# A change to a kernel

A Trainium2 kernel in Tile. Each change is traced through the code before it is run; then its result is given, and at the end why.

## The inputs

From the reference program:

~~~python
kernel_name = 'mk_sandwich_d1_jaxref_r4_72d827'
_drawn_inputs = setup_inputs
def setup_inputs(seed: int=0):
    np.random.seed(seed)
    _w = jnp.asarray
    def _L0_attn_setup():
        import jax, jax.numpy as jnp
        import numpy as np
        D_MODEL = 256
        NUM_HEADS = 16
        D_H = D_MODEL // NUM_HEADS
        BATCH, SEQ = (4, 512)
        key = jax.random.key(seed)
        kx, kq, kk, kv, ko = jax.random.split(key, 5)
        sigma = (2.0 / (D_MODEL + D_MODEL)) ** 0.5
        def trunc(k):
            return jax.random.truncated_normal(k, -3.0, 3.0, (D_MODEL, D_MODEL), dtype=jnp.float32) * sigma
        return {'x': jax.random.normal(kx, (BATCH, SEQ, D_MODEL), dtype=jnp.float32), 'Wq': trunc(kq), 'Wk': trunc(kk), 'Wv': trunc(kv), 'Wo': trunc(ko)}
    _L0_attn_in = _L0_attn_setup()
    def _L0_ffn_setup():
        import jax, jax.numpy as jnp
        import numpy as np
        ALPHA = 1.702
        LIMIT = 7.0
        TOP_K = 2
        key = jax.random.key(seed)
        ks = jax.random.split(key, 4)
        B, S, H, E, I = (2, 256, 256, 8, 512)
        return {'hidden_states': jax.random.normal(ks[0], (B, S, H), jnp.float32), 'router_weight': jax.random.normal(ks[1], (E, H), jnp.float32), 'router_bias': jnp.zeros((E,), jnp.float32), 'gate_up_proj': jax.random.normal(ks[2], (E, H, 2 * I), jnp.float32) * 0.02, 'gate_up_bias': jnp.zeros((E, 2 * I), jnp.float32), 'down_proj': jax.random.normal(ks[3], (E, I, H), jnp.float32) * 0.02, 'down_bias': jnp.zeros((E, H), jnp.float32)}
    _L0_ffn_in = _L0_ffn_setup()
    _d = {'L0_attn_x': _L0_attn_in['x'], 'L0_attn_Wq': _L0_attn_in['Wq'], 'L0_attn_Wk': _L0_attn_in['Wk'], 'L0_attn_Wv': _L0_attn_in['Wv'], 'L0_attn_Wo': _L0_attn_in['Wo'], 'L0_ffn_router_weight': _L0_ffn_in['router_weight'], 'L0_ffn_router_bias': _L0_ffn_in['router_bias'], 'L0_ffn_gate_up_proj': _L0_ffn_in['gate_up_proj'], 'L0_ffn_gate_up_bias': _L0_ffn_in['gate_up_bias'], 'L0_ffn_down_proj': _L0_ffn_in['down_proj'], 'L0_ffn_down_bias': _L0_ffn_in['down_bias']}
    _x0 = _d['L0_attn_x']
    _d['L0_attn_x'] = jax.random.normal(jax.random.fold_in(jax.random.key(seed), 1), (8, 1024, 256), dtype=_x0.dtype)
    del _x0
    return _d
def setup_inputs(seed=0):
    import zlib
    import numpy as np
    out = dict(_drawn_inputs(seed))
    spreads = {'L0_ffn_router_bias': (0.0, 0.486),
     'L0_ffn_gate_up_bias': (0.0, 0.1),
     'L0_ffn_down_bias': (0.0, 0.1)}
    factors = {}
    for name, (base, spread) in spreads.items():
        noise = np.random.default_rng([zlib.crc32(name.encode()), seed]).standard_normal(out[name].shape)
        drawn = base * np.exp(spread * noise) if base else spread * noise
        out[name] = jnp.asarray(drawn.astype(out[name].dtype))
    for name, factor in factors.items():
        out[name] = (out[name] * factor).astype(out[name].dtype)
    return out
~~~

## The kernel

This version passes the check below. Parts that the changes do not touch are left out, as marked.

~~~python
import itertools
from collections import deque
from contextlib import ExitStack
import concourse.bass as bass
import concourse.tile as tile
from concourse import mybir
from concourse.bass import ds, ts
from concourse.masks import make_identity
from concourse._compat import with_exitstack
F32 = mybir.dt.float32
AF = mybir.ActivationFunctionType
ALU = mybir.AluOpType
AX = mybir.AxisListType
PSUM = bass.MemoryType.PSUM
P = 128
EPS = 1e-5
NEG = -3.0e38
ALPHA = 1.702
LIMIT = 7.0
def lockstep(*gens):
    live = list(gens)
    while live:
        for g in list(live):
            if next(g, "end") == "end":
                live.remove(g)
# ... lines 26 to 41 left out
):
    nc = tc.nc
    B, S, D = x.shape
    H = 16
    DH = D // H
    HS = 32
    HG = P // HS
    NG = H // HG
    VS = DH + 1
    KT = D // P
    NB = S // P
    QC = 512
    NC = S // QC
    E = router_w.shape[0]
    FF = down.shape[1]
    FT = FF // P
    TB = 512
    NT = B * S // TB
    NTB = TB // P
    I32 = mybir.dt.int32
    TOPK = 2
    TS = 256
    TN = TS // P
    R = B * S + TS
    ROWS = E * R + TS
    NTILES = (B * S * TOPK - E) // TS + E
    const = ctx.enter_context(tc.tile_pool(name="const", bufs=1))
    small = ctx.enter_context(tc.tile_pool(name="small", bufs=4))
    dram = ctx.enter_context(tc.tile_pool(name="dram", bufs=1, space=bass.MemoryType.DRAM))
    x1_dram = [
        dram.tile([P, NTB, D], F32, tag=f"x1d{t}", name=f"x1d{t}") for t in range(NT)
    ]
    xs_dram = dram.tile([ROWS, D], F32, name="xsd")
    ys_dram = dram.tile([NTILES * TS, D], F32, name="ysd")
    bias_dram = dram.tile([E, P, 2 * FT + D], F32, name="biasd")
    x_t = x.rearrange("b (t n p) d -> (b t) p n d", p=P, n=NTB)
    out_t = out.rearrange("b (t n p) d -> (b t) p n d", p=P, n=NTB)
    ident = const.tile([P, P], F32, name="ident")
    make_identity(nc, ident)
    nhalf = const.tile([P, NTB], F32, name="nhalf")
    nc.gpsimd.memset(nhalf, -0.5)
    cmask = const.tile([P, QC], F32, name="cmask")
# ... lines 84 to 88 left out
    lower = const.tile([P, NTB, E, E], F32, name="lower")
# ... lines 90 to 94 left out
    upper = const.tile([P, NTB, E, E], F32, name="upper")
# ... lines 96 to 100 left out
    before = const.tile([P, P], F32, name="before")
# ... lines 102 to 106 left out
    ones = const.tile([P, P], F32, name="ones")
    nc.gpsimd.memset(ones, 1.0)
    region = const.tile([P, NTB, E], F32, name="region")
# ... lines 110 to 113 left out
    zeros = const.tile([P, TN, D], F32, name="zeros")
    nc.gpsimd.memset(zeros, 0.0)
    wT = {
        name: const.tile([P, KT, D], F32, name=f"w{name}T") for name in ("q", "k", "v", "o")
    }
    rwT = const.tile([P, KT, E], F32, name="rwT")
    rbias = const.tile([P, NTB, E], F32, name="rbias")
    slots = const.tile([P, NT, TOPK, NTB], I32, name="slots")
    is_r = const.tile([P, NT, TOPK, NTB, E], F32, name="is_r")
    chosen_w = const.tile([P, NT, TOPK, NTB], F32, name="chosen_w")
    count = const.tile([P, E], F32, name="count")
    nc.gpsimd.memset(count, 0.0)
    attn = ExitStack()
    xp = attn.enter_context(tc.tile_pool(name="xload", bufs=2))
    def load_x(b):
        xt = xp.tile([P, NB, D], F32, tag="x", name=f"x_{b}")
        for t in range(NB // NTB):
            nc.sync.dma_start(out=xt[:, ts(t, NTB), :], in_=x_t[b * (NB // NTB) + t])
        return xt
    xs = {0: load_x(0)}
    with tc.tile_pool(name="wprep", bufs=2) as wp, tc.tile_pool(
        name="wprep_ps", bufs=2, space=PSUM
    ) as wps:
        for name, w in (("q", wq), ("k", wk), ("v", wv), ("o", wo)):
            wr = wp.tile([P, KT, D], F32, tag="wr")
            nc.sync.dma_start(out=wr, in_=w.rearrange("(t p) i -> p t i", p=P))
            for kt in range(KT):
                ps = wps.tile([P, KT, P], F32, tag="wps")
# ... lines 142 to 148 left out
        rwr = wp.tile([E, D], F32, tag="rwr")
        nc.sync.dma_start(out=rwr, in_=router_w)
        ps = wps.tile([P, KT, E], F32, tag="wps")
        for kt in range(KT):
            nc.tensor.transpose(ps[:, kt, :], rwr[:, ts(kt, P)], ident[:E, :E])
        nc.vector.tensor_copy(rwT, ps)
        gubr = wp.tile([E * 2 * FT, P], F32, tag="gubr")
        nc.sync.dma_start(out=gubr, in_=gate_up_b.rearrange("e (c p) -> (e c) p", p=P))
        ps = wps.tile([P, E * 2 * FT], F32, tag="wps")
        nc.tensor.transpose(ps, gubr, ident[: E * 2 * FT, : E * 2 * FT])
        bias = wp.tile([P, E, 2 * FT + D], F32, tag="bias")
# ... lines 160 to 170 left out
    def ln_stats(src, nb):
        st = small.tile([P, NTB, 6], F32, tag="st", name="st")
        mv = small.tile([P, NTB, 2], F32, tag="mv", name="mv")
        for n in range(nb):
            nc.vector.bn_stats(st[:, n, :], src[:, n, :])
            nc.vector.bn_aggr(mv[:, n, :], st[:, n, :])
        ve = small.tile([P, NTB], F32, tag="ve", name="ve")
        nc.vector.tensor_scalar(
            ve[:, :nb], mv[:, :nb, 1:2].rearrange("p n c -> p (n c)"), EPS, None, ALU.add
        )
        rstd = small.tile([P, NTB], F32, tag="rstd", name="rstd")
        nc.gpsimd.tensor_tensor(rstd[:, :nb], ve[:, :nb], nhalf[:, :nb], ALU.pow)
        return mv, rstd
    def ln_apply(dst, src, mv, rstd, n):
        nc.vector.tensor_scalar(
            dst, src, mv[:, n, 0:1], rstd[:, n : n + 1], ALU.subtract, ALU.mult
        )
    with attn:
        ap1 = attn.enter_context(tc.tile_pool(name="attn1", bufs=1))
        ap2 = attn.enter_context(tc.tile_pool(name="attn2", bufs=2))
        ptp = attn.enter_context(tc.tile_pool(name="pt", bufs=3))
        ps_a = attn.enter_context(tc.tile_pool(name="ps_a", bufs=3, space=PSUM))
        ps_b = attn.enter_context(tc.tile_pool(name="ps_b", bufs=3, space=PSUM))
        ps_v = attn.enter_context(tc.tile_pool(name="ps_v", bufs=1, space=PSUM))
        ps_m = attn.enter_context(tc.tile_pool(name="ps_m", bufs=1, space=PSUM))
        NU = 3
        vps, qPs, kPs = [], [], []
        uns, xnTs = {}, {}
        for i in range(2):
            vp = ap1.tile([P, NB, H * VS + HS - VS], F32, name=f"vpad{i}")
            nc.gpsimd.memset(vp, 1.0)
            vps.append(vp)
        for i in range(NU):
            qPs.append(ap1.tile([P, S], F32, name=f"qP{i}"))
            kp = ap1.tile([P, S], F32, name=f"kP{i}")
            nc.gpsimd.memset(kp, 1.0)
            kPs.append(kp)
        def prep(b):
            xt = xs[b]
            xnT = ap1.tile([P, KT, S], F32, tag="xnT", name=f"xnT_{b}")
            xnTs[b] = xnT
            for t in range(NB // NTB):
                mv, rstd = ln_stats(xt[:, ts(t, NTB), :], NTB)
                yield
                xn = ap2.tile([P, NTB, D], F32, tag="xn", name=f"xn_{b}_{t}")
                for n in range(NTB):
                    ln_apply(xn[:, n, :], xt[:, t * NTB + n, :], mv, rstd, n)
                yield
                for kt in range(KT):
                    ps = ps_m.tile([P, NTB, P], F32, tag="m", name=f"xps_{b}_{t}_{kt}")
                    for n in range(NTB):
                        nc.tensor.transpose(ps[:, n, :], xn[:, n, ts(kt, P)], ident)
                    nc.scalar.copy(xnT[:, kt, ts(t, TB)], ps.rearrange("p n c -> p (n c)"))
                    yield
            for n2 in range(NB // 2):
                ps = ps_m.tile([P, 2, D], F32, tag="m", name=f"vps_{b}_{n2}")
                for k in range(2):
                    for kt in range(KT):
                        nc.tensor.matmul(
                            ps[:, k, :], lhsT=xnT[:, kt, ts(2 * n2 + k, P)], rhs=wT["v"][:, kt, :],
                            start=(kt == 0), stop=(kt == KT - 1),
                        )
                nc.scalar.copy(
                    vps[b % 2][:, ts(n2, 2), : H * VS].rearrange(
                        "p n (h c) -> p n h c", c=VS
                    )[:, :, :, :DH],
                    ps.rearrange("p n (h d) -> p n h d", d=DH),
                )
                yield
        def project(b):
            for g2 in range(NG // 2):
                for name in ("q", "k"):
                    un = ap1.tile([P, S], F32, tag=f"un{name}{g2}", name=f"un{name}_{b}_{g2}")
                    uns[b, g2, name] = un
                    for c in range(NC):
                        ps = ps_m.tile([P, QC], F32, tag="m", name=f"pj{name}_{b}_{g2}_{c}")
                        for kt in range(KT):
                            nc.tensor.matmul(
                                ps, lhsT=wT[name][:, kt, ts(g2, P)], rhs=xnTs[b][:, kt, ts(c, QC)],
                                start=(kt == 0), stop=(kt == KT - 1),
                            )
                        nc.scalar.copy(un[:, ts(c, QC)], ps)
                        yield
        def spread(u):
            b, g = divmod(u, NG)
            for name, dsts in (("q", qPs), ("k", kPs)):
                for hh in range(HG):
                    nc.sync.dma_start(
                        out=dsts[u % NU][ds(hh * HS, DH), :],
                        in_=uns[b, g // 2, name][ds((g % 2 * HG + hh) * DH, DH), :],
                    )
        A_TILES, B_TILES = [], []
# ... lines 263 to 267 left out
        def maxima_tiles(u):
            b, g = divmod(u, NG)
            qP, kP = qPs[u % NU], kPs[u % NU]
            mx = ap2.tile([P, HG, NB, NC], F32, tag="mx", name=f"mx_{u}")
            nc.gpsimd.memset(mx, NEG)
            def rows(c):
                n = QC // P
                nm = ap2.tile([P, HG, n], F32, tag="nm", name=f"nm_{u}_{c}")
                nc.vector.tensor_reduce(nm, mx[:, :, ts(c, n), :], AX.X, ALU.max, negate=True)
                yield
                ps = ps_m.tile([HG * n, P], F32, tag="m", name=f"nmps_{u}_{c}")
                nc.tensor.transpose(ps, nm.rearrange("p h i -> p (h i)"), ident)
                nmT = ap2.tile([HG * n, P], F32, tag="nmT", name=f"nmT_{u}_{c}")
                nc.vector.tensor_copy(nmT, ps)
                for hh in range(HG):
                    nc.sync.dma_start(
                        out=qP[hh * HS + DH : hh * HS + DH + 1, ts(c, QC)].rearrange(
                            "o (i q) -> o i q", q=P
                        ),
                        in_=nmT[ts(hh, n), :],
                    )
                yield
            left = {c: sum(i * P // QC == c for i, _, _ in A_TILES) for c in range(NC)}
            def head(k, hh):
                i, c, w = A_TILES[k]
                r = ds(hh * HS, DH)
                ps = ps_a.tile([P, QC], F32, tag="a", name=f"sa_{u}_{k}_{hh}")
                def scores():
                    nc.tensor.matmul(
                        ps[:, :w], lhsT=qP[r, ts(i, P)], rhs=kP[r, ds(c * QC, w)],
                        start=True, stop=True,
                    )
                def reduce():
                    m = mx[:, hh, i, c : c + 1]
                    if c == i * P // QC:
                        nc.vector.tensor_tensor_reduce(
                            out=ps[:, :w], in0=ps[:, :w], in1=cmask[:, QC - w :],
                            scale=1.0, scalar=NEG, op0=ALU.add, op1=ALU.max, accum_out=m,
                        )
                    else:
                        nc.vector.tensor_reduce(m, ps[:, :w], AX.X, ALU.max)
                return scores, reduce
            def done(k):
                c = A_TILES[k][0] * P // QC
                left[c] -= 1
                if not left[c]:
                    back.appendleft(rows(c))
            return head, done
        def values_tiles(u):
            b, g = divmod(u, NG)
            qP, kP, vp = qPs[u % NU], kPs[u % NU], vps[b % 2]
            state = {}
            def head(k, hh):
                c, j, off = B_TILES[k]
                if k not in state:
                    state[k] = ptp.tile([P, HG, QC], F32, tag="pT", name=f"pT_{u}_{k}")
                pT = state[k]
                r = ds(hh * HS, VS)
                ps = ps_b.tile([P, QC], F32, tag="b", name=f"sb_{u}_{k}_{hh}")
                def scores():
                    nc.tensor.matmul(
                        ps[:, off:], lhsT=kP[r, ts(j, P)], rhs=qP[r, ds(c * QC + off, QC - off)],
                        start=True, stop=True,
                    )
                def exps():
                    nc.scalar.activation(pT[:, hh, off:], ps[:, off:], AF.Exp)
                return scores, exps
            def masked(k):
                c, j, off = B_TILES[k]
                if j * P >= c * QC:
                    d = state[k][:, :, off : off + P]
                    nc.gpsimd.affine_select(
                        out=d, in_=d, compare_op=ALU.is_ge, fill=0.0,
                        base=0, pattern=[[0, HG], [1, P]], channel_multiplier=-1,
                    )
            def weighted(k):
                c, j, off = B_TILES[k]
                last = j == (c + 1) * QC // P - 1
                if j == 0:
                    state["av"] = ps_v.tile([P, QC], F32, tag="v", name=f"av_{u}_{c}")
                av, pT = state["av"], state.pop(k)
                for hh in range(HG):
                    nc.tensor.matmul(
                        av[ds(hh * HS, HS), off:],
                        lhsT=vp[:, j, ds((g * HG + hh) * VS, HS)],
                        rhs=pT[:, hh, off:],
                        start=(j == 0), stop=last,
                    )
                if last:
                    avs = ap2.tile([P, QC], F32, tag="avs", name=f"avs_{u}_{c}")
                    nc.scalar.copy(avs, av)
                    back.appendleft(normalize(u, c, avs))
            return head, masked, weighted
        a_toks = {}
        def normalize(u, c, avs):
            b, g = divmod(u, NG)
            n = QC // P
            if (b, c) not in a_toks:
                a_toks[b, c] = ap2.tile([P, n, H, DH], F32, tag=f"atok{c}", name=f"atok_{b}_{c}")
            a = a_toks[b, c]
            ps = ps_m.tile([P, n, P], F32, tag="m", name=f"avt_{u}_{c}")
            for i in range(n):
                nc.tensor.transpose(ps[:, i, :], avs[:, ts(i, P)], ident)
            ph = ps.rearrange("p i (h r) -> p i h r", r=HS)
            rec = ap2.tile([P, n, HG], F32, tag="rec", name=f"rec_{u}_{c}")
            nc.vector.reciprocal(rec, ph[:, :, :, DH : DH + 1].rearrange("p i h o -> p i (h o)"))
            nc.vector.tensor_tensor(
                a[:, :, ts(g, HG), :], ph[:, :, :, :DH],
                rec.unsqueeze(3).to_broadcast([P, n, HG, DH]), ALU.mult,
            )
            if g == NG - 1:
                back.appendleft(finish(b, c))
            yield
        def finish(b, c):
            a = a_toks.pop((b, c)).rearrange("p n h d -> p n (h d)")
            aT = ap2.tile([P, KT, QC], F32, tag="aT", name=f"aT_{b}_{c}")
            for kt in range(KT):
                ps = ps_m.tile([P, NTB, P], F32, tag="m", name=f"aps_{b}_{c}_{kt}")
                for n in range(NTB):
                    nc.tensor.transpose(ps[:, n, :], a[:, n, ts(kt, P)], ident)
                nc.scalar.copy(aT[:, kt, :], ps.rearrange("p n q -> p (n q)"))
                yield
            y = ap2.tile([P, NTB, D], F32, tag="y", name=f"y_{b}_{c}")
            for n2 in range(NTB // 2):
                ps = ps_m.tile([P, 2, D], F32, tag="m", name=f"yps_{b}_{c}_{n2}")
                for k in range(2):
                    for kt in range(KT):
                        nc.tensor.matmul(
                            ps[:, k, :], lhsT=aT[:, kt, ts(n2 * 2 + k, P)], rhs=wT["o"][:, kt, :],
                            start=(kt == 0), stop=(kt == KT - 1),
                        )
                nc.scalar.copy(y[:, ts(n2, 2), :], ps)
                yield
            mv, rstd = ln_stats(y, NTB)
            yield
            for n in range(NTB):
                ln_apply(y[:, n, :], y[:, n, :], mv, rstd, n)
            nc.gpsimd.tensor_tensor(y, y, xs[b][:, ts(c, NTB), :], ALU.add)
            nc.sync.dma_start(out=x1_dram[b * NC + c], in_=y)
            back.appendleft(route(b * NC + c, y))
            yield
        def route(t, x1):
            mv, rstd = ln_stats(x1, NTB)
            yield
            xn = ap2.tile([P, NTB, D], F32, tag="xn2", name=f"xn2_{t}")
            for n in range(NTB):
                ln_apply(xn[:, n, :], x1[:, n, :], mv, rstd, n)
            yield
            xT = ap1.tile([P, KT, TB], F32, tag="xT", name=f"xT_{t}")
            for kt in range(KT):
                ps = ps_m.tile([P, NTB, P], F32, tag="m", name=f"x2ps_{t}_{kt}")
                for n in range(NTB):
                    nc.tensor.transpose(ps[:, n, :], xn[:, n, ts(kt, P)], ident)
                nc.scalar.copy(xT[:, kt, :], ps.rearrange("p n c -> p (n c)"))
                yield
            lps = ps_m.tile([P, NTB, E], F32, tag="m", name=f"lps_{t}")
            for n in range(NTB):
                for kt in range(KT):
                    nc.tensor.matmul(
                        lps[:, n, :], lhsT=xT[:, kt, ts(n, P)], rhs=rwT[:, kt, :],
                        start=(kt == 0), stop=(kt == KT - 1),
                    )
            lg = ap2.tile([P, NTB, E], F32, tag="lg", name=f"lg_{t}")
            nc.vector.tensor_tensor(lg, lps, rbias, ALU.add)
            mx = small.tile([P, NTB], F32, tag="lmx", name="lmx")
            nc.vector.tensor_reduce(mx, lg, AX.X, ALU.max)
# ... lines 434 to 436 left out
            sc = ap2.tile([P, NTB, E], F32, tag="sc", name=f"sc_{t}")
# ... lines 438 to 440 left out
            yield
            sm = small.tile([P, NTB], F32, tag="lsm", name="lsm")
            nc.vector.tensor_reduce(sm, sc, AX.X, ALU.add)
            nc.vector.reciprocal(sm, sm)
            nc.vector.tensor_tensor(
                sc, sc, sm.unsqueeze(2).to_broadcast([P, NTB, E]), ALU.mult
            )
            rank = ap2.tile([P, NTB, E], F32, tag="rank", name=f"rank_{t}")
            s_j = sc.unsqueeze(2).to_broadcast([P, NTB, E, E])
            s_e = sc.unsqueeze(3).to_broadcast([P, NTB, E, E])
            gt = ap1.tile([P, NTB, E, E], F32, tag="gt", name=f"gt_{t}")
            ge = ap1.tile([P, NTB, E, E], F32, tag="ge", name=f"ge_{t}")
            nc.vector.tensor_tensor(gt, s_j, s_e, ALU.is_gt)
            nc.vector.tensor_tensor(ge, s_j, s_e, ALU.is_ge)
            nc.vector.tensor_tensor(gt, gt, upper, ALU.mult)
            nc.vector.tensor_tensor(ge, ge, lower, ALU.mult)
            nc.vector.tensor_tensor(ge, ge, gt, ALU.add)
            nc.vector.tensor_reduce(rank, ge, AX.X, ALU.add)
            yield
            chosen = ap2.tile([P, NTB, E], F32, tag="chosen", name=f"chosen_{t}")
            for r in range(TOPK):
                nc.vector.tensor_scalar(is_r[:, t, r], rank, float(r), None, ALU.is_equal)
            nc.vector.tensor_scalar(chosen, rank, float(TOPK), None, ALU.is_lt)
            cps = ps_m.tile([P, 2, NTB, E], F32, tag="m", name=f"cps_{t}")
            for k, m in enumerate((before, ones)):
                nc.tensor.matmul(
                    cps[:, k].rearrange("p n e -> p (n e)"), lhsT=m,
                    rhs=chosen.rearrange("p n e -> p (n e)"), start=True, stop=True,
                )
            slot = ap2.tile([P, NTB, E], F32, tag="slot", name=f"slot_{t}")
            nc.vector.tensor_tensor(slot, cps[:, 0], region, ALU.add)
            for n in range(NTB):
                nc.vector.tensor_tensor(slot[:, n, :], slot[:, n, :], count, ALU.add)
                nc.vector.tensor_tensor(count, count, cps[:, 1, n, :], ALU.add)
            yield
            for of, dst in ((slot, slots), (sc, chosen_w)):
                pick = ap2.tile([P, TOPK, NTB, E], F32, tag="pick", name=f"pick_{t}")
# ... lines 478 to 480 left out
                if dst is slots:
                    sf = ap2.tile([P, TOPK, NTB], F32, tag="sf", name=f"sf_{t}")
                    nc.vector.tensor_reduce(sf, pick, AX.X, ALU.add)
                    nc.vector.tensor_copy(slots[:, t], sf)
                else:
                    nc.vector.tensor_reduce(chosen_w[:, t], pick, AX.X, ALU.add)
            for n in range(NTB):
                for r in range(TOPK):
                    nc.gpsimd.indirect_dma_start(
                        out=xs_dram[:, :],
                        out_offset=bass.IndirectOffsetOnAxis(ap=slots[:, t, r, n : n + 1], axis=0),
                        in_=xn[:, n, :], in_offset=None,
                    )
                    yield
        back = deque()
        def pump(n):
            while n and back:
                job = back[0]
                if next(job, "end") == "end":
                    back.remove(job)
                else:
                    n -= 1
        K = len(A_TILES)
        DELAY = 2
        for _ in itertools.chain(prep(0), project(0)):
            pass
        spread(0)
        second, late = None, deque()
        for u in range(B * NG + 1):
            first = None
            if u < B * NG:
                b, g = divmod(u, NG)
                if b + 1 < B:
                    if g == 2:
                        while back:
                            pump(1)
                        xs[b + 1] = load_x(b + 1)
                        back.append(prep(b + 1))
                    if g == 3:
                        while back:
                            pump(1)
                        back.append(project(b + 1))
                if g < NG - 1:
                    spread(u + 1)
                first = maxima_tiles(u)
            for k in range(K):
                for pair in range(2):
                    heads = []
                    for i in range(2):
                        if first:
                            heads.append(first[0](k, 2 * pair + i))
                        if second:
                            heads.append(second[0](k, 2 * (1 - pair) + i))
                    for scores, _ in reversed(heads):
                        scores()
                    for _, use in heads:
                        use()
                    if not pair and (len(late) > DELAY - 1 or (late and not second)):
                        f, kk = late.popleft()
                        f(kk)
                if first:
                    first[1](k)
                if second:
                    second[1](k)
                    late.append((second[2], k))
                pump(2 if back and len(back) > 2 else 1)
            if u < B * NG and g == NG - 1 and b + 1 < B:
                while back:
                    pump(1)
                spread(u + 1)
            second = values_tiles(u) if first else None
        while late:
            f, kk = late.popleft()
            f(kk)
        while back:
            pump(1)
    m1 = ctx.enter_context(tc.tile_pool(name="moe1", bufs=1))
    m2 = ctx.enter_context(tc.tile_pool(name="moe2", bufs=2))
    m3 = ctx.enter_context(tc.tile_pool(name="moe3", bufs=3))
    ps_gu = ctx.enter_context(tc.tile_pool(name="ps_gu", bufs=4, space=PSUM))
    ps_dn = ctx.enter_context(tc.tile_pool(name="ps_dn", bufs=2, space=PSUM))
    ps_x = ctx.enter_context(tc.tile_pool(name="ps_x", bufs=2, space=PSUM))
    cnt = m1.tile([P, E], I32, name="cnt")
    nc.vector.tensor_scalar(cnt, count, float(TS - 1), None, ALU.add)
    nc.vector.tensor_scalar(cnt, cnt, TS.bit_length() - 1, None, ALU.logical_shift_right)
    ntile = m1.tile([P, E], F32, name="ntile")
    nc.vector.tensor_copy(ntile, cnt)
    ends = m1.tile([P, E], F32, name="ends")
# ... lines 569 to 573 left out
    step = m1.tile([P, E], F32, name="step")
    nc.vector.tensor_scalar(step, ntile, float(-TS), float(R), ALU.mult, ALU.add)
    itile = m1.tile([P, NTILES, E], F32, name="itile")
# ... lines 577 to 580 left out
    past = m1.tile([P, NTILES, E], F32, name="past")
# ... lines 582 to 584 left out
    tab = m1.tile([P, 2, NTILES], F32, name="tab")
# ... lines 586 to 595 left out
    itab = m1.tile([P, 2, NTILES], I32, name="itab")
    nc.vector.tensor_copy(itab, tab)
    shift = m1.tile([P, E], F32, name="shift")
# ... lines 599 to 602 left out
    moved = m1.tile([P, nr, E], F32, name="moved")
# ... lines 604 to 607 left out
    places = m1.tile([P, nr], F32, name="places")
# ... lines 609 to 612 left out
    yslots = m1.tile([P, NT, TOPK, NTB], I32, name="yslots")
    nc.vector.tensor_copy(yslots.rearrange("p t r n -> p (t r n)"), places)
    tail = m1.tile([P, E], F32, name="tail")
    nc.vector.tensor_tensor(tail, count, region[:, 0, :], ALU.add)
    itail = m1.tile([P, E], I32, name="itail")
    nc.vector.tensor_copy(itail, tail)
    def loaded(ap, most):
        return nc.values_load(
            ap, engines=[mybir.EngineType.SP], min_val=0, max_val=most,
            skip_runtime_bounds_check_because="tables made on the chip from counts of tokens",
        )
    def rows(dram_tile, at):
        return dram_tile[ds(at, TS), :].rearrange("(n p) d -> p n d", p=P)
    nc.sync.dma_start(out=rows(xs_dram, E * R), in_=zeros)
    for e in range(E):
        at = loaded(itail[0:1, e : e + 1], E * R)
        nc.sync.dma_start(out=rows(xs_dram, at), in_=zeros)
    def load_tile(i):
        e = loaded(itab[0:1, 0, i : i + 1], E - 1)
        at = loaded(itab[0:1, 1, i : i + 1], E * R)
        xs_sb = m3.tile([P, TN, D], F32, tag="xs", name=f"xs_{i}")
        nc.sync.dma_start(out=xs_sb, in_=rows(xs_dram, at))
        wg = m3.tile([P, KT, 2 * FF], F32, tag="wg", name=f"wg_{i}")
# ... lines 636 to 638 left out
        bs = m3.tile([P, 2 * FT + D], F32, tag="bs", name=f"bs_{i}")
# ... lines 640 to 642 left out
        wd = m3.tile([P, FT, D], F32, tag="wd", name=f"wd_{i}")
# ... lines 644 to 647 left out
    def turned(i, xs_sb):
        ps = ps_x.tile([P, KT, TS], F32, tag="x", name=f"xtps_{i}")
        for kt in range(KT):
            for n in range(TN):
                nc.tensor.transpose(ps[:, kt, ts(n, P)], xs_sb[:, n, ts(kt, P)], ident)
        xT = m2.tile([P, KT, TS], F32, tag="xsT", name=f"xsT_{i}")
        nc.scalar.copy(xT, ps)
        return xT
    def hidden(i, xT, wg, bs, act):
        for f in range(FT):
            ps = ps_gu.tile([P, 2, TS], F32, tag="gu", name=f"gu_{i}_{f}")
# ... lines 659 to 666 left out
            gt = m3.tile([P, TS], F32, tag="gate", name=f"gate_{i}_{f}")
# ... lines 668 to 670 left out
            sg = m3.tile([P, TS], F32, tag="sig", name=f"sig_{i}_{f}")
            nc.scalar.activation(sg, gt, AF.Sigmoid, scale=ALPHA)
            up = m3.tile([P, TS], F32, tag="up", name=f"up_{i}_{f}")
# ... lines 674 to 681 left out
    def lower_half(i, act, wd, bs):
        ps = ps_dn.tile([P, TN, D], F32, tag="dn", name=f"dn_{i}")
# ... lines 684 to 690 left out
        y = m2.tile([P, TN, D], F32, tag="ys", name=f"ys_{i}")
# ... lines 692 to 696 left out
    AHEAD = 2
# ... lines 698 to 700 left out
    for i in range(NTILES):
        if i + AHEAD < NTILES:
            loads[i + AHEAD] = load_tile(i + AHEAD)
        _, wg, bs, wd = loads.pop(i)
        act = m2.tile([P, FT, TS], F32, tag="act", name=f"act_{i}")
# ... lines 706 to 713 left out
    def load_both(t):
        x1 = m3.tile([P, NTB, D], F32, tag="x1", name=f"x1_{t}")
        nc.sync.dma_start(out=x1, in_=x1_dram[t])
        yy = m3.tile([P, TOPK, NTB, D], F32, tag="yy", name=f"yy_{t}")
        for n in range(NTB):
            for r in range(TOPK):
                nc.gpsimd.indirect_dma_start(
                    out=yy[:, r, n, :], out_offset=None, in_=ys_dram[:, :],
                    in_offset=bass.IndirectOffsetOnAxis(ap=yslots[:, t, r, n : n + 1], axis=0),
                )
        return x1, yy
    both = {t: load_both(t) for t in range(2)}
    for t in range(NT):
        if t + 2 < NT:
            both[t + 2] = load_both(t + 2)
        x1, yy = both.pop(t)
        acc = m2.tile([P, NTB, D], F32, tag="acc", name=f"acc_{t}")
# ... lines 731 to 738 left out
        mv, rstd = ln_stats(acc, NTB)
        for n in range(NTB):
            ln_apply(acc[:, n, :], acc[:, n, :], mv, rstd, n)
        o = m2.tile([P, NTB, D], F32, tag="o", name=f"o_{t}")
        nc.gpsimd.tensor_tensor(o, acc, x1, ALU.add)
        nc.sync.dma_start(out=out_t[t], in_=o)
_INS = [
# ... lines 746 to 749 left out
_OUTS = [((8, 1024, 256), "float32")]
def kernel(**inputs):
# ... lines 752 to 758 left out
    for name in _INS:
        a = _np.ascontiguousarray(inputs[name])
        arrays[f"in_{name}_dram"] = a
        args.append(
            nc.dram_tensor(
# ... lines 764 to 766 left out
    for i, (shape, dtype) in enumerate(_OUTS):
        dt = _mybir.dt.from_np(_np.dtype(dtype))
        args.append(nc.dram_tensor(f"out_{i}_dram", shape, dt, kind="ExternalOutput").ap())
# ... lines 770 to 775 left out
~~~

## The check

Each version is built for the chip and then run in the instruction-level simulator with its race detector on. The run must end, and the outputs must be finite and agree with the reference within bounds. A version can fail by a data race, a semaphore race, a deadlock, NaN or inf, wrong values, a read of memory that it has not written, or a refusal by the build. The simulator fills memory that was never written with NaN and refuses most reads of bytes that still belong to an earlier tile. Tile gives a tile its slot at its first write; tiles of one tag take their slots in the order in which the code first writes them, while other ready work may be reordered; a deadlock over slots is found when the kernel is built. The race detector takes semaphore waits and drains, with what follows from them, as order. Queue order serves between TensorE's matmuls and transposes, except in the row-tile case below; on another engine it does not order a compute instruction's write after an earlier compute instruction's read, whatever the distance. It also counts as data races, when nothing orders them, two engines on one PSUM bank and 32-partition quadrant, reads included; two matmuls from different row tiles of one tiling mode into one bank and quadrant; and two Pool instructions in which different Q7 cores both read or both write the same 16 partitions, the cores being counted from each operand's start partition. A wait on an engine's compute instruction covers its earlier compute instructions. Most reads of SBUF or PSUM bytes last written under another tensor's name are refused, padding included.

## Change 1, to the kernel above

~~~diff
--- before.py
+++ after.py
@@ -124,7 +124,7 @@
     count = const.tile([P, E], F32, name="count")
     nc.gpsimd.memset(count, 0.0)
     attn = ExitStack()
-    xp = attn.enter_context(tc.tile_pool(name="xload", bufs=2))
+    xp = attn.enter_context(tc.tile_pool(name="xload", bufs=3))
     def load_x(b):
         xt = xp.tile([P, NB, D], F32, tag="x", name=f"x_{b}")
         for t in range(NB // NTB):
@@ -168,19 +168,28 @@
         nc.sync.dma_start(out=bias_dram.rearrange("e p c -> p e c"), in_=bias)
         for n in range(NTB):
             nc.sync.dma_start(out=rbias[:, n, :], in_=router_b.partition_broadcast(P))
-    def ln_stats(src, nb):
+    def ln_steps(src, nb):
         st = small.tile([P, NTB, 6], F32, tag="st", name="st")
         mv = small.tile([P, NTB, 2], F32, tag="mv", name="mv")
         for n in range(nb):
             nc.vector.bn_stats(st[:, n, :], src[:, n, :])
             nc.vector.bn_aggr(mv[:, n, :], st[:, n, :])
+            yield 0, 0.6, 0
         ve = small.tile([P, NTB], F32, tag="ve", name="ve")
         nc.vector.tensor_scalar(
             ve[:, :nb], mv[:, :nb, 1:2].rearrange("p n c -> p (n c)"), EPS, None, ALU.add
         )
         rstd = small.tile([P, NTB], F32, tag="rstd", name="rstd")
         nc.gpsimd.tensor_tensor(rstd[:, :nb], ve[:, :nb], nhalf[:, :nb], ALU.pow)
+        yield 0, 0.3, 0
         return mv, rstd
+    def ln_stats(src, nb):
+        steps = ln_steps(src, nb)
+        while True:
+            try:
+                next(steps)
+            except StopIteration as end:
+                return end.value
     def ln_apply(dst, src, mv, rstd, n):
         nc.vector.tensor_scalar(
             dst, src, mv[:, n, 0:1], rstd[:, n : n + 1], ALU.subtract, ALU.mult
@@ -190,9 +199,8 @@
         ap2 = attn.enter_context(tc.tile_pool(name="attn2", bufs=2))
         ptp = attn.enter_context(tc.tile_pool(name="pt", bufs=3))
         ps_a = attn.enter_context(tc.tile_pool(name="ps_a", bufs=3, space=PSUM))
-        ps_b = attn.enter_context(tc.tile_pool(name="ps_b", bufs=3, space=PSUM))
+        ps_b = attn.enter_context(tc.tile_pool(name="ps_b", bufs=4, space=PSUM))
         ps_v = attn.enter_context(tc.tile_pool(name="ps_v", bufs=1, space=PSUM))
-        ps_m = attn.enter_context(tc.tile_pool(name="ps_m", bufs=1, space=PSUM))
         NU = 3
         vps, qPs, kPs = [], [], []
         uns, xnTs = {}, {}
@@ -210,20 +218,19 @@
             xnT = ap1.tile([P, KT, S], F32, tag="xnT", name=f"xnT_{b}")
             xnTs[b] = xnT
             for t in range(NB // NTB):
-                mv, rstd = ln_stats(xt[:, ts(t, NTB), :], NTB)
-                yield
+                mv, rstd = yield from ln_steps(xt[:, ts(t, NTB), :], NTB)
                 xn = ap2.tile([P, NTB, D], F32, tag="xn", name=f"xn_{b}_{t}")
                 for n in range(NTB):
                     ln_apply(xn[:, n, :], xt[:, t * NTB + n, :], mv, rstd, n)
-                yield
+                    yield 0, 0.45, 0
                 for kt in range(KT):
-                    ps = ps_m.tile([P, NTB, P], F32, tag="m", name=f"xps_{b}_{t}_{kt}")
+                    ps = ps_b.tile([P, NTB, P], F32, tag="b", name=f"xps_{b}_{t}_{kt}")
                     for n in range(NTB):
                         nc.tensor.transpose(ps[:, n, :], xn[:, n, ts(kt, P)], ident)
                     nc.scalar.copy(xnT[:, kt, ts(t, TB)], ps.rearrange("p n c -> p (n c)"))
-                    yield
+                    yield 0.5, 0, 0.6
             for n2 in range(NB // 2):
-                ps = ps_m.tile([P, 2, D], F32, tag="m", name=f"vps_{b}_{n2}")
+                ps = ps_b.tile([P, 2, D], F32, tag="b", name=f"vps_{b}_{n2}")
                 for k in range(2):
                     for kt in range(KT):
                         nc.tensor.matmul(
@@ -236,21 +243,21 @@
                     )[:, :, :, :DH],
                     ps.rearrange("p n (h d) -> p n h d", d=DH),
                 )
-                yield
+                yield 1.75, 0, 0.6
         def project(b):
             for g2 in range(NG // 2):
                 for name in ("q", "k"):
                     un = ap1.tile([P, S], F32, tag=f"un{name}{g2}", name=f"un{name}_{b}_{g2}")
                     uns[b, g2, name] = un
                     for c in range(NC):
-                        ps = ps_m.tile([P, QC], F32, tag="m", name=f"pj{name}_{b}_{g2}_{c}")
+                        ps = ps_b.tile([P, QC], F32, tag="b", name=f"pj{name}_{b}_{g2}_{c}")
                         for kt in range(KT):
                             nc.tensor.matmul(
                                 ps, lhsT=wT[name][:, kt, ts(g2, P)], rhs=xnTs[b][:, kt, ts(c, QC)],
                                 start=(kt == 0), stop=(kt == KT - 1),
                             )
                         nc.scalar.copy(un[:, ts(c, QC)], ps)
-                        yield
+                        yield 1.75, 0, 0.6
         def spread(u):
             b, g = divmod(u, NG)
             for name, dsts in (("q", qPs), ("k", kPs)):
@@ -274,8 +281,8 @@
                 n = QC // P
                 nm = ap2.tile([P, HG, n], F32, tag="nm", name=f"nm_{u}_{c}")
                 nc.vector.tensor_reduce(nm, mx[:, :, ts(c, n), :], AX.X, ALU.max, negate=True)
-                yield
-                ps = ps_m.tile([HG * n, P], F32, tag="m", name=f"nmps_{u}_{c}")
+                yield 0, 0.2, 0
+                ps = ps_b.tile([HG * n, P], F32, tag="b", name=f"nmps_{u}_{c}")
                 nc.tensor.transpose(ps, nm.rearrange("p h i -> p (h i)"), ident)
                 nmT = ap2.tile([HG * n, P], F32, tag="nmT", name=f"nmT_{u}_{c}")
                 nc.vector.tensor_copy(nmT, ps)
@@ -286,7 +293,7 @@
                         ),
                         in_=nmT[ts(hh, n), :],
                     )
-                yield
+                yield 0.1, 0.3, 0
             left = {c: sum(i * P // QC == c for i, _, _ in A_TILES) for c in range(NC)}
             def head(k, hh):
                 i, c, w = A_TILES[k]
@@ -365,7 +372,7 @@
             if (b, c) not in a_toks:
                 a_toks[b, c] = ap2.tile([P, n, H, DH], F32, tag=f"atok{c}", name=f"atok_{b}_{c}")
             a = a_toks[b, c]
-            ps = ps_m.tile([P, n, P], F32, tag="m", name=f"avt_{u}_{c}")
+            ps = ps_b.tile([P, n, P], F32, tag="b", name=f"avt_{u}_{c}")
             for i in range(n):
                 nc.tensor.transpose(ps[:, i, :], avs[:, ts(i, P)], ident)
             ph = ps.rearrange("p i (h r) -> p i h r", r=HS)
@@ -377,19 +384,19 @@
             )
             if g == NG - 1:
                 back.appendleft(finish(b, c))
-            yield
+            yield 0.5, 0.65, 0
         def finish(b, c):
             a = a_toks.pop((b, c)).rearrange("p n h d -> p n (h d)")
             aT = ap2.tile([P, KT, QC], F32, tag="aT", name=f"aT_{b}_{c}")
             for kt in range(KT):
-                ps = ps_m.tile([P, NTB, P], F32, tag="m", name=f"aps_{b}_{c}_{kt}")
+                ps = ps_b.tile([P, NTB, P], F32, tag="b", name=f"aps_{b}_{c}_{kt}")
                 for n in range(NTB):
                     nc.tensor.transpose(ps[:, n, :], a[:, n, ts(kt, P)], ident)
                 nc.scalar.copy(aT[:, kt, :], ps.rearrange("p n q -> p (n q)"))
-                yield
+                yield 0.5, 0, 0.6
             y = ap2.tile([P, NTB, D], F32, tag="y", name=f"y_{b}_{c}")
             for n2 in range(NTB // 2):
-                ps = ps_m.tile([P, 2, D], F32, tag="m", name=f"yps_{b}_{c}_{n2}")
+                ps = ps_b.tile([P, 2, D], F32, tag="b", name=f"yps_{b}_{c}_{n2}")
                 for k in range(2):
                     for kt in range(KT):
                         nc.tensor.matmul(
@@ -397,30 +404,29 @@
                             start=(kt == 0), stop=(kt == KT - 1),
                         )
                 nc.scalar.copy(y[:, ts(n2, 2), :], ps)
-                yield
-            mv, rstd = ln_stats(y, NTB)
-            yield
+                yield 1.75, 0, 0.6
+            mv, rstd = yield from ln_steps(y, NTB)
             for n in range(NTB):
                 ln_apply(y[:, n, :], y[:, n, :], mv, rstd, n)
-            nc.gpsimd.tensor_tensor(y, y, xs[b][:, ts(c, NTB), :], ALU.add)
+                nc.gpsimd.tensor_tensor(y[:, n, :], y[:, n, :], xs[b][:, c * NTB + n, :], ALU.add)
+                yield 0, 0.45, 0
             nc.sync.dma_start(out=x1_dram[b * NC + c], in_=y)
             back.appendleft(route(b * NC + c, y))
-            yield
+            yield 0, 0, 0
         def route(t, x1):
-            mv, rstd = ln_stats(x1, NTB)
-            yield
+            mv, rstd = yield from ln_steps(x1, NTB)
             xn = ap2.tile([P, NTB, D], F32, tag="xn2", name=f"xn2_{t}")
             for n in range(NTB):
                 ln_apply(xn[:, n, :], x1[:, n, :], mv, rstd, n)
-            yield
+                yield 0, 0.45, 0
             xT = ap1.tile([P, KT, TB], F32, tag="xT", name=f"xT_{t}")
             for kt in range(KT):
-                ps = ps_m.tile([P, NTB, P], F32, tag="m", name=f"x2ps_{t}_{kt}")
+                ps = ps_b.tile([P, NTB, P], F32, tag="b", name=f"x2ps_{t}_{kt}")
                 for n in range(NTB):
                     nc.tensor.transpose(ps[:, n, :], xn[:, n, ts(kt, P)], ident)
                 nc.scalar.copy(xT[:, kt, :], ps.rearrange("p n c -> p (n c)"))
-                yield
-            lps = ps_m.tile([P, NTB, E], F32, tag="m", name=f"lps_{t}")
+                yield 0.5, 0, 0.6
+            lps = ps_b.tile([P, NTB, E], F32, tag="b", name=f"lps_{t}")
             for n in range(NTB):
                 for kt in range(KT):
                     nc.tensor.matmul(
@@ -429,6 +435,7 @@
                     )
             lg = ap2.tile([P, NTB, E], F32, tag="lg", name=f"lg_{t}")
             nc.vector.tensor_tensor(lg, lps, rbias, ALU.add)
+            yield 0.9, 0.2, 0
             mx = small.tile([P, NTB], F32, tag="lmx", name="lmx")
             nc.vector.tensor_reduce(mx, lg, AX.X, ALU.max)
             nc.vector.tensor_tensor(
@@ -438,13 +445,14 @@
             nc.scalar.activation(
                 sc.rearrange("p n e -> p (n e)"), lg.rearrange("p n e -> p (n e)"), AF.Exp
             )
-            yield
+            yield 0, 0.4, 0.2
             sm = small.tile([P, NTB], F32, tag="lsm", name="lsm")
             nc.vector.tensor_reduce(sm, sc, AX.X, ALU.add)
             nc.vector.reciprocal(sm, sm)
             nc.vector.tensor_tensor(
                 sc, sc, sm.unsqueeze(2).to_broadcast([P, NTB, E]), ALU.mult
             )
+            yield 0, 0.5, 0
             rank = ap2.tile([P, NTB, E], F32, tag="rank", name=f"rank_{t}")
             s_j = sc.unsqueeze(2).to_broadcast([P, NTB, E, E])
             s_e = sc.unsqueeze(3).to_broadcast([P, NTB, E, E])
@@ -452,27 +460,30 @@
             ge = ap1.tile([P, NTB, E, E], F32, tag="ge", name=f"ge_{t}")
             nc.vector.tensor_tensor(gt, s_j, s_e, ALU.is_gt)
             nc.vector.tensor_tensor(ge, s_j, s_e, ALU.is_ge)
+            yield 0, 0.8, 0
             nc.vector.tensor_tensor(gt, gt, upper, ALU.mult)
             nc.vector.tensor_tensor(ge, ge, lower, ALU.mult)
+            yield 0, 0.8, 0
             nc.vector.tensor_tensor(ge, ge, gt, ALU.add)
             nc.vector.tensor_reduce(rank, ge, AX.X, ALU.add)
-            yield
+            yield 0, 0.8, 0
             chosen = ap2.tile([P, NTB, E], F32, tag="chosen", name=f"chosen_{t}")
             for r in range(TOPK):
                 nc.vector.tensor_scalar(is_r[:, t, r], rank, float(r), None, ALU.is_equal)
             nc.vector.tensor_scalar(chosen, rank, float(TOPK), None, ALU.is_lt)
-            cps = ps_m.tile([P, 2, NTB, E], F32, tag="m", name=f"cps_{t}")
+            cps = ps_b.tile([P, 2, NTB, E], F32, tag="b", name=f"cps_{t}")
             for k, m in enumerate((before, ones)):
                 nc.tensor.matmul(
                     cps[:, k].rearrange("p n e -> p (n e)"), lhsT=m,
                     rhs=chosen.rearrange("p n e -> p (n e)"), start=True, stop=True,
                 )
+            yield 0.2, 0.5, 0
             slot = ap2.tile([P, NTB, E], F32, tag="slot", name=f"slot_{t}")
             nc.vector.tensor_tensor(slot, cps[:, 0], region, ALU.add)
             for n in range(NTB):
                 nc.vector.tensor_tensor(slot[:, n, :], slot[:, n, :], count, ALU.add)
                 nc.vector.tensor_tensor(count, count, cps[:, 1, n, :], ALU.add)
-            yield
+                yield 0, 0.4, 0
             for of, dst in ((slot, slots), (sc, chosen_w)):
                 pick = ap2.tile([P, TOPK, NTB, E], F32, tag="pick", name=f"pick_{t}")
                 nc.vector.tensor_tensor(
@@ -484,6 +495,7 @@
                     nc.vector.tensor_copy(slots[:, t], sf)
                 else:
                     nc.vector.tensor_reduce(chosen_w[:, t], pick, AX.X, ALU.add)
+                yield 0, 0.6, 0
             for n in range(NTB):
                 for r in range(TOPK):
                     nc.gpsimd.indirect_dma_start(
@@ -491,69 +503,76 @@
                         out_offset=bass.IndirectOffsetOnAxis(ap=slots[:, t, r, n : n + 1], axis=0),
                         in_=xn[:, n, :], in_offset=None,
                     )
-                    yield
+                    yield 0, 0.1, 0
         back = deque()
-        def pump(n):
-            while n and back:
+        credit = [0.0, 0.0, 0.0]
+        def pump(*us):
+            for i, more in enumerate(us):
+                credit[i] = min(credit[i] + more, 1.0)
+            while back and min(credit) >= 0:
                 job = back[0]
-                if next(job, "end") == "end":
+                cost = next(job, None)
+                if cost is None:
                     back.remove(job)
                 else:
-                    n -= 1
+                    for i, c in enumerate(cost):
+                        credit[i] -= c
+        def finish_all():
+            while back:
+                if next(back[0], None) is None:
+                    back.popleft()
         K = len(A_TILES)
         DELAY = 2
-        for _ in itertools.chain(prep(0), project(0)):
-            pass
-        spread(0)
-        second, late = None, deque()
-        for u in range(B * NG + 1):
-            first = None
-            if u < B * NG:
-                b, g = divmod(u, NG)
-                if b + 1 < B:
-                    if g == 2:
-                        while back:
-                            pump(1)
+        engines = mybir.EngineType
+        with tc.manual_schedule(
+            engines={engines.PE, engines.Activation, engines.DVE, engines.Pool}
+        ):
+            for _ in itertools.chain(prep(0), project(0)):
+                pass
+            spread(0)
+            second, late = None, deque()
+            for u in range(B * NG + 1):
+                first = None
+                if u < B * NG:
+                    b, g = divmod(u, NG)
+                    if b + 1 < B and g == 1:
                         xs[b + 1] = load_x(b + 1)
                         back.append(prep(b + 1))
-                    if g == 3:
-                        while back:
-                            pump(1)
+                    if g < NG - 1:
+                        spread(u + 1)
+                    if b + 1 < B and g == 2:
                         back.append(project(b + 1))
-                if g < NG - 1:
+                    first = maxima_tiles(u)
+                for k in range(K):
+                    for pair in range(2):
+                        heads = []
+                        for i in range(2):
+                            if first:
+                                heads.append(first[0](k, 2 * pair + i))
+                            if second:
+                                heads.append(second[0](k, 2 * (1 - pair) + i))
+                        for scores, _ in reversed(heads):
+                            scores()
+                        for _, use in heads:
+                            use()
+                        if not pair and (len(late) > DELAY - 1 or (late and not second)):
+                            f, kk = late.popleft()
+                            f(kk)
+                        if pair:
+                            if first:
+                                first[1](k)
+                            if second:
+                                second[1](k)
+                                late.append((second[2], k))
+                        pump(0.45, 0.4, 0.6)
+                if u < B * NG and g == NG - 1 and b + 1 < B:
+                    finish_all()
                     spread(u + 1)
-                first = maxima_tiles(u)
-            for k in range(K):
-                for pair in range(2):
-                    heads = []
-                    for i in range(2):
-                        if first:
-                            heads.append(first[0](k, 2 * pair + i))
-                        if second:
-                            heads.append(second[0](k, 2 * (1 - pair) + i))
-                    for scores, _ in reversed(heads):
-                        scores()
-                    for _, use in heads:
-                        use()
-                    if not pair and (len(late) > DELAY - 1 or (late and not second)):
-                        f, kk = late.popleft()
-                        f(kk)
-                if first:
-                    first[1](k)
-                if second:
-                    second[1](k)
-                    late.append((second[2], k))
-                pump(2 if back and len(back) > 2 else 1)
-            if u < B * NG and g == NG - 1 and b + 1 < B:
-                while back:
-                    pump(1)
-                spread(u + 1)
-            second = values_tiles(u) if first else None
-        while late:
-            f, kk = late.popleft()
-            f(kk)
-        while back:
-            pump(1)
+                second = values_tiles(u) if first else None
+            while late:
+                f, kk = late.popleft()
+                f(kk)
+            finish_all()
     m1 = ctx.enter_context(tc.tile_pool(name="moe1", bufs=1))
     m2 = ctx.enter_context(tc.tile_pool(name="moe2", bufs=2))
     m3 = ctx.enter_context(tc.tile_pool(name="moe3", bufs=3))
~~~

### Trace

1. Hunks in order.
 - `xload` bufs 2→3.
 - `ln_stats` becomes generator `ln_steps` plus a draining wrapper; `small` tags st, mv, ve, rstd keep 4 slots.
 - `ps_b` 3→4 and `ps_m` removed; all "m" tiles become tag "b".
 - Yields now carry (PE, DVE, ACT) costs. New yields fall inside ln, `ln_apply`, the gt/ge chain, after `cps` and in the count loop.
 - The residual add in `finish` is split per n.
 - `pump` uses credit, capped at 1; `finish_all` drains.
 - `tc.manual_schedule` covers PE, Activation, DVE and Pool.
 - prep is queued at g==1 and project at g==2, without draining `back` first. `pump(0.45, 0.4, 0.6)` runs after every pair.

2. PSUM space. ps_a 3 + ps_b 4 + ps_v 1 = 8 banks of 2 KiB. Each "b" tile is at most 512 fp32, one bank. The Trainium skill's PSUM page gives 8 banks per partition. This fits.

3. SBUF. `xload` adds one [P, 8, 256] fp32 tile, 8 KiB per partition. The total cannot be formed, because lines are left out. Left there.

4. Pool and operands. `nc.gpsimd.tensor_tensor(y[:, n, :], y[:, n, :], xs[b][:, c * NTB + n, :], ALU.add)` uses SBUF only and the same partitions on each operand. `c * NTB + n` covers 0..7 of NB=8. Closed by the index.

5. Could `spread` read `uns` too early, or `project` overwrite it too soon? `project(b+1)` is appended at g==2, after `spread(u + 1)` has emitted the g=3 reads. `finish_all()` stands before `spread(u + 1)` at g==3. Both closed. `xs[b+1]` reuses the slot of b-2, whose finishes were drained at the end of b-1.

6. Could `rows(1)` be emitted after the scores that need its maxima? With A_TILES and B_TILES taken as the 12 causal tiles each (lines 263-267 are left out), it is queued at k=11 and needed at k=4 of the next unit, 9 pumps later. The deepest PE debt, 1.75, recovers in 4 pumps, and a `normalize` on top costs one or two more. It is emitted in time, unless `finish` is pushed above it first; at u=28 and u=29 the counts in step 9 show `rows` already emitted.

7. `cps` is held across four yields while score pairs take "b" slots. Slots come from a free pool; one held leaves three, and a pair needs two. No failure follows from this alone.

8. `back` is a stack: `appendleft` lets a newer job suspend an older one. With PE, ACT, DVE and Pool kept in code order, a tile held by a suspended job is released only by instructions that come later on its engine. How many finish/route jobs can nest? `finish` and `route` hold `y`: tag "y" in `ap2`, 2 slots. `y` lives until the last `ln_apply(xn[:, n, :], x1[:, n, :], ...)` of its route.
 One finish plus route costs DVE 0.65+2.7+1.8 and then 2.7+1.8+0.2+0.4+0.5+2.4+0.5+1.6+1.2+0.8, about 17.25. A unit of 24 pumps grants 9.6, less 2.3 for rows and normalize. Two routes therefore need more than four units.
 For b<7, `finish_all` at g==3 empties the stack. At u=31 it is skipped because `b + 1 < B` is false, so jobs of b=6 can still be open when those of b=7 begin.

9. Run by hand from u=28.
 - normalize(27,0) comes at k=5 with credit (1,1,1). aT takes two steps; y0 and y1 cost 1.75 PE each; ln starts at the tenth pump.
 - At u=29 k=1, normalize(27,1) suspends finish(6,0) after its first apply. finish(6,1), then route 13, run above it. Two `y` tiles are live: allowed.
 - In u=29, y1 of finish(6,1) falls at k=4, second pair. PE then climbs -1.35, -0.9, -0.45, and nominally 0 at k=6, first pair. In binary floating point, starting from the exact 0 left by the two 0.5 costs, the roundings leave about -1e-16, so that pump does nothing and DVE credit 0.25 is lost to the cap.
 - Route 13 ends near k=9 of u=31. finish(6,0) then does its last three applies, and route 12 begins near k=11 of u=31 or shortly before.

10. Where is route 12 at u=32, k=5? u=32 has no `rows` jobs of its own, but pays the last step or two of `rows(1)` of u=31 and one normalize of 0.65. Ten pumps give 4.0. Four bn steps of 0.6, 0.3 and the applies of 0.45 take route 12 to its third apply at the second pair of k=4; the fourth waits. Without the lost 0.25 the fourth would just have been emitted, so the margin is narrow.

11. At k=5 of u=32, `weighted` pushes normalize(31,0), which pushes finish(7,0) above route 12. It takes the second "y" slot and, being PE-bound for about nine pumps, is still in its ln or applies after k=11. The `late` loop then pushes normalize(31,1), and `finish_all` drains the front job first: finish(7,1) asks for a third "y" through `nc.scalar.copy(y[:, ts(n2, 2), :], ps)`.
 The first slot waits for route 12's fourth apply, the second for finish and route 14. Both are later in DVE order than the `ln_steps(y, NTB)` that reads the third tile. This is a cycle over slots.

12. Does a slightly different count escape? A little further on, route 12 would hold `xT`, then `gt` and `ge`, each one slot in `ap1`. Route 15 writes the same tags before route 12 resumes, so those positions cycle too. Gaps such as the one between the last apply and `xT`, or from `lps` to `gt`, are free.

13. Data order. Tile derives waits from accesses, and interleaved `count` updates still give distinct slots. No race was found. Nothing shown lets wrong values come earlier.

14. Forecast: the build most likely finds a slot deadlock at the tail, on "y" with routes 12, 14 and 15 nested. Doubt remains over the narrow credit margin, the left-out tile lists, and how strictly the manual schedule holds order.

Verdict before the run: it deadlocks (chance of passing: 27 in 100).

### Result

The version deadlocked.

~~~text
DeadlockException: Deadlock detected!
Tile y_7_0_16473 (needed by I-16479, InstTensorCopy from kernel.py::406) is waiting for a slot of tag 'y' of pool 'attn2' (bufs=2); all of that tag's slots are held by y_6_1_14708, y_7_1_16410.
If the tiles on a line above must be live at the same time, raise bufs= for their tag or give some of them another tag.
  line 789, in kernel: with _tile.TileContext(nc) as tc:
~~~

## Trying a fix

Steps 8 and 11 found it, with the halves swapped: `y_7_0` waits while suspended jobs hold `y_6_1` and `y_7_1`, so `B_TILES` likely visits c=1 first. `finish` is to queue behind open finish/route work; a third slot would still leave `xT`, `gt` and `ge` nesting at positions a little further on, as in step 12.

~~~diff
--- before.py
+++ after.py
@@ -384,5 +384,5 @@
             )
             if g == NG - 1:
-                back.appendleft(finish(b, c))
+                back.append(finish(b, c))
             yield 0.5, 0.65, 0
         def finish(b, c):
~~~

A new `finish` now starts only after earlier finish and route jobs end, since each route still goes to the front. Only `rows` and `normalize` interrupt, and they take neither `y` nor the single-slot tags. A finish may now follow `prep`, but `finish_all` drains it before `xs` or `atok` slots return. No space is added. A race hidden by the failed build remains the main risk. Chance of passing: 80 in 100.

The patched version passed the check.

The run confirms that queue order for `finish` removes the deadlock; the patched version was not run on a chip. It cures the fault and keeps the whole change. It gives up starting a `finish` ahead of open jobs. Whether `xT`, `gt` and `ge` would cycle with a third `y` slot was not run, and the `B_TILES` order is a guess from tile names. Draining at u=31 alone would still let the two b=7 jobs nest.

## Why change 1 failed

The message reports the wait and the holders. A tile waits for a slot until its holder's last reader is done, so under a fixed order that reader must come before the waiting tile's own write and dependants on any engine they share.

The stack also stands in the passing kernel. There, ordering was not manual, `finish` and `route` had fewer steps, and `pump` counted steps instead of credit; which of these protected it is not run.

On a chip. The build stops while the instructions are being ordered, so no program exists and nothing reaches a chip.

The trace in hindsight. Steps 8 and 11 decided it: 17.25 per job against 9.6 − 2.3 = 7.3 per unit puts two jobs at about 4.7 units. Both sums recount, but the 0.65 of a normalize stands in both; without it a job costs 16.6 and two take about 4.5 units, so step 8's "more than four units" holds.

False in step 11: "finish(7,1) asks for a third "y""; the asking tile belongs to finish(7,0), and finish(7,1) already holds a slot. "The first slot waits for route 12's fourth apply" is false too: that holder's route is 13. The second slot waits for route 15, not 14, and normalize(31,0) is the later push. Step 9's "Route 13 ends near k=9 of u=31" is false, since its `y` was still held at the deadlock. Step 14's "routes 12, 14 and 15 nested" should be the jobs of routes 13 and 15, with finish(7,0) on top before its route 14 begins.

The likely source is step 9's "normalize(27,0) comes at k=5", which assumed an order of the left-out `B_TILES`; the names suggest c=1 first. Step 10's narrow margin rests on that guess, and step 6's positions, k=11 and k=4, rest on the same left-out lists. The doubt about manual order is settled by the deadlock; step 12's alternatives are not run.

To carry over. When a work queue is a stack and engine order becomes manual, count how many suspended jobs can each hold a slot of one tag, especially at the tail where the periodic drain is skipped.
